# A change to a kernel

A Trainium2 kernel in Tile. Each change is traced through the code before it is run; then its result is given, and at the end why.

## The inputs

From the reference program:

~~~python
kernel_name = 'mk_sandwich_d1_jaxref_r4_2e9ffb'
_drawn_inputs = setup_inputs
def setup_inputs(seed: int=0):
    np.random.seed(seed)
    _w = jnp.asarray
    def _L0_attn_setup():
        import math
        import jax, jax.numpy as jnp
        import numpy as np
        N_HEADS = 16
        D_EMBED = 256
        key = jax.random.key(seed)
        ks = jax.random.split(key, 5)
        b, l, d = (2, 512, D_EMBED)
        return {'x': jax.random.normal(ks[0], (b, l, d), dtype=jnp.float32), 'w_in': jax.random.normal(ks[1], (3 * d, d), dtype=jnp.float32) * 0.02, 'b_in': jax.random.normal(ks[2], (3 * d,), dtype=jnp.float32) * 0.02, 'w_out': jax.random.normal(ks[3], (d, d), dtype=jnp.float32) * 0.02, 'b_out': jax.random.normal(ks[4], (d,), dtype=jnp.float32) * 0.02}
    _L0_attn_in = _L0_attn_setup()
    def _L0_ffn_setup():
        import jax, jax.numpy as jnp
        import numpy as np
        B, S, D, F, E, R = (4, 512, 256, 1024, 8, 4)
        key = jax.random.key(seed)
        ks = jax.random.split(key, 8)
        s_in = 1.0 / np.sqrt(D)
        s_ff = 1.0 / np.sqrt(F)
        return {'hidden_states': jax.random.normal(ks[0], (B, S, D), jnp.float32), 'gate_W': jax.random.normal(ks[1], (E, D), jnp.float32) * s_in, 'gate_b': jnp.zeros((E,), jnp.float32), 'wi_W': jax.random.normal(ks[2], (F, D), jnp.float32) * s_in, 'wi_b': jnp.zeros((F,), jnp.float32), 'wo_W': jax.random.normal(ks[3], (D, F), jnp.float32) * s_ff, 'wo_b': jnp.zeros((D,), jnp.float32), 'lora_A': jax.random.normal(ks[4], (E, R, D), jnp.float32) * s_in, 'lora_B': jax.random.normal(ks[5], (E, F, R), jnp.float32) * 0.02}
    _L0_ffn_in = _L0_ffn_setup()
    _d = {'L0_attn_x': _L0_attn_in['x'], 'L0_attn_w_in': _L0_attn_in['w_in'], 'L0_attn_b_in': _L0_attn_in['b_in'], 'L0_attn_w_out': _L0_attn_in['w_out'], 'L0_attn_b_out': _L0_attn_in['b_out'], 'L0_ffn_gate_W': _L0_ffn_in['gate_W'], 'L0_ffn_gate_b': _L0_ffn_in['gate_b'], 'L0_ffn_wi_W': _L0_ffn_in['wi_W'], 'L0_ffn_wi_b': _L0_ffn_in['wi_b'], 'L0_ffn_wo_W': _L0_ffn_in['wo_W'], 'L0_ffn_wo_b': _L0_ffn_in['wo_b'], 'L0_ffn_lora_A': _L0_ffn_in['lora_A'], 'L0_ffn_lora_B': _L0_ffn_in['lora_B']}
    _x0 = _d['L0_attn_x']
    _d['L0_attn_x'] = jax.random.normal(jax.random.fold_in(jax.random.key(seed), 1), (8, 512, 256), dtype=_x0.dtype)
    del _x0
    return _d
def setup_inputs(seed=0):
    import zlib
    import numpy as np
    out = dict(_drawn_inputs(seed))
    spreads = {'L0_ffn_gate_b': (0.0, 0.1), 'L0_ffn_wi_b': (0.0, 0.1), 'L0_ffn_wo_b': (0.0, 0.1)}
    factors = {}
    for name, (base, spread) in spreads.items():
        noise = np.random.default_rng([zlib.crc32(name.encode()), seed]).standard_normal(out[name].shape)
        drawn = base * np.exp(spread * noise) if base else spread * noise
        out[name] = jnp.asarray(drawn.astype(out[name].dtype))
    for name, factor in factors.items():
        out[name] = (out[name] * factor).astype(out[name].dtype)
    return out
~~~

## The kernel

This version passes the check below.

~~~python
from contextlib import ExitStack
import numpy as np
import concourse.bass as bass
import concourse.tile as tile
from concourse import mybir
from concourse._compat import with_exitstack
from concourse.masks import make_identity
F32 = mybir.dt.float32
AF = mybir.ActivationFunctionType
ALU = mybir.AluOpType
AX = mybir.AxisListType
P = 128
H = 16
HD = 16
NE = 8
R = 4
EPS = 1e-5
SCALE = 0.25
@with_exitstack
def kernel_body(
    ctx: ExitStack,
    tc: tile.TileContext,
    x: bass.AP,
    wqk: bass.AP,
    bqk: bass.AP,
    wv: bass.AP,
    bv: bass.AP,
    wout: bass.AP,
    bout: bass.AP,
    wga: bass.AP,
    gb: bass.AP,
    wi: bass.AP,
    wib: bass.AP,
    lb: bass.AP,
    wo: bass.AP,
    wob: bass.AP,
    out: bass.AP,
):
    nc = tc.nc
    B, L, D = x.shape
    NC = L // P
    ND = D // P
    NF = wi.shape[2] // P
    NG = H // 4
    const = ctx.enter_context(tc.tile_pool(name="const", bufs=1))
    io = ctx.enter_context(tc.tile_pool(name="io", bufs=3))
    work = ctx.enter_context(tc.tile_pool(name="work", bufs=2))
    small = ctx.enter_context(tc.tile_pool(name="small", bufs=3))
    ps_s = ctx.enter_context(tc.tile_pool(name="ps_s", bufs=3, space=bass.MemoryType.PSUM))
    ps_w = ctx.enter_context(tc.tile_pool(name="ps_w", bufs=2, space=bass.MemoryType.PSUM))
    xts = {}
    def load_x(b):
        xts[b] = io.tile([P, NC, D], F32, tag="xt", name=f"xt_{b}")
        nc.sync.dma_start(out=xts[b], in_=x[b].rearrange("(p c) d -> p c d", c=NC))
    load_x(0)
    def resident(name, src):
        t = const.tile(list(src.shape), F32, tag=name, name=name)
        nc.sync.dma_start(out=t, in_=src)
        return t
    def on_all_partitions(name, src):
        t = const.tile([P, src.shape[0]], F32, tag=name, name=name)
        nc.sync.dma_start(out=t, in_=src.partition_broadcast(P))
        return t
    wqk_sb = resident("wqk", wqk)
    bqk_sb = resident("bqk", bqk)
    wv_sb = resident("wv", wv)
    bv_sb = on_all_partitions("bv", bv)
    load_x(1)
    wout_sb = resident("wout", wout)
    bout_sb = on_all_partitions("bout", bout)
    wga_sb = resident("wga", wga)
    gb_sb = on_all_partitions("gb", gb)
    wi_sb = resident("wi", wi)
    wib_sb = resident("wib", wib)
    lb_sb = resident("lb", lb)
    wo_sb = resident("wo", wo)
    wob_sb = on_all_partitions("wob", wob)
    ident = const.tile([P, P], F32, tag="ident", name="ident")
    make_identity(nc, ident)
    mhalf = const.tile([P, NC], F32, tag="mhalf", name="mhalf")
    nc.gpsimd.memset(mhalf, -0.5)
    rank = const.tile([P, NE], F32, tag="rank", name="rank")
    for e in range(NE):
        nc.gpsimd.memset(rank[:, e : e + 1], float(NE - e))
    bq_sb = const.tile([P, NG], F32, tag="bq", name="bq")
    nc.vector.tensor_scalar_mul(bq_sb, bqk_sb[:, 0, :], SCALE)
    def over_tokens(v, n):
        return v.unsqueeze(1).to_broadcast([P, NC, n])
    def rstd_of(mv, name):
        rstd = small.tile([P, NC], F32, tag="rstd", name=name)
        nc.gpsimd.tensor_scalar(rstd, mv[:, :, 1], EPS, None, ALU.add)
        nc.gpsimd.tensor_tensor(rstd, rstd, mhalf, ALU.pow)
        return rstd
    def stats_of(src, c, st, mv):
        nc.vector.bn_stats(st[:, c, :], src[:, c, :])
        nc.vector.bn_aggr(mv[:, c, :], st[:, c, :])
    def others_first(n):
        for _ in range(n):
            yield
    def layernorm(src, name):
        st = small.tile([P, NC, nc.vector.BN_STATS_DIM], F32, tag="st", name=f"st_{name}")
        mv = small.tile([P, NC, nc.vector.BN_AGGR_DIM], F32, tag="mv", name=f"mv_{name}")
        for c in range(NC):
            stats_of(src, c, st, mv)
        yield
        rstd = rstd_of(mv, f"rstd_{name}")
        dst = work.tile([P, NC, D], F32, tag="ln", name=f"ln_{name}")
        for c in range(NC):
            nc.gpsimd.tensor_scalar(
                dst[:, c, :], src[:, c, :], mv[:, c, 0:1], rstd[:, c : c + 1],
                ALU.subtract, ALU.mult,
            )
        yield from others_first(4)
        return dst
    def transposed(src, name, tag):
        dst = work.tile([P, ND, L], F32, tag="T", name=f"{tag}_{name}")
        for dc in range(ND):
            ps = ps_w.tile([P, L], F32, tag="ps", name=f"pst_{tag}_{name}_{dc}")
            for c in range(NC):
                nc.tensor.transpose(
                    ps[:, c * P : (c + 1) * P], src[:, c, dc * P : (dc + 1) * P], ident
                )
            nc.vector.tensor_copy(dst[:, dc, :], ps)
            yield
        return dst
    def project(b, st):
        xn = yield from layernorm(xts[b], f"x_{b}")
        xnT = yield from transposed(xn, f"{b}", "xnT")
        qk = work.tile([P, 2, NG, L], F32, tag="qk", name=f"qk_{b}")
        for g in range(NG):
            for t in range(2):
                ps = ps_w.tile([P, L], F32, tag="ps", name=f"psqk_{b}_{g}_{t}")
                for dc in range(ND):
                    nc.tensor.matmul(
                        ps, wqk_sb[:, dc, t, g, :], xnT[:, dc, :],
                        start=(dc == 0), stop=(dc == ND - 1),
                    )
                nc.scalar.activation(
                    qk[:, t, g, :], ps, AF.Identity,
                    bias=(bq_sb[:, g : g + 1], bqk_sb[:, 1, g : g + 1])[t],
                    scale=(SCALE, 1.0)[t],
                )
                yield
        v = work.tile([P, NC, D], F32, tag="v", name=f"v_{b}")
        for c in range(NC):
            ps = ps_w.tile([P, L], F32, tag="ps", name=f"psv_{b}_{c}")
            for dc in range(ND):
                nc.tensor.matmul(
                    ps[:, :D], xnT[:, dc, c * P : (c + 1) * P], wv_sb[:, dc, :],
                    start=(dc == 0), stop=(dc == ND - 1),
                )
            nc.vector.tensor_add(v[:, c, :], ps[:, :D], bv_sb)
            yield
        st["qk"], st["v"] = qk, v
    def scores(b, st):
        qk = st["qk"]
        esum = work.tile([P, NC, H], F32, tag="esum", name=f"esum_{b}")
        for c in range(NC):
            for g in range(NG):
                for j in range(2):
                    sc = ps_s.tile([P, 2, L], F32, tag="sc", name=f"sc_{b}_{c}_{g}_{j}")
                    for i in range(2):
                        r0 = 32 * (2 * j + i)
                        nc.tensor.matmul(
                            sc[:, i, :],
                            qk[r0 : r0 + HD, 0, g, c * P : (c + 1) * P],
                            qk[r0 : r0 + HD, 1, g, :],
                            start=True, stop=True,
                        )
                    nmax = small.tile([P, 2], F32, tag="nmax", name=f"nmax_{b}_{c}_{g}_{j}")
                    nc.vector.tensor_reduce(nmax, sc, AX.X, ALU.max, negate=True)
                    for i in range(2):
                        h = 4 * g + 2 * j + i
                        nc.scalar.activation(
                            sc[:, i, :], sc[:, i, :], AF.Exp, bias=nmax[:, i : i + 1],
                            accum_out=esum[:, c, h : h + 1],
                        )
                    yield
        st["esum"] = esum
    def attend_and_feed(b, st):
        esum, v = st["esum"], st["v"]
        rden = small.tile([P, NC, H], F32, tag="rden", name=f"rden_{b}")
        nc.vector.reciprocal(rden, esum)
        asum = small.tile([P, NC, H], F32, tag="asum", name=f"asum_{b}")
        nc.vector.tensor_mul(asum, esum, rden)
        o = work.tile([P, NC, D], F32, tag="o", name=f"o_{b}")
        nc.gpsimd.tensor_tensor(
            o.rearrange("p c (h d) -> p (c h) d", d=HD),
            v.rearrange("p c (h d) -> p (c h) d", d=HD),
            asum.rearrange("p c h -> p (c h)").unsqueeze(2).to_broadcast([P, NC * H, HD]),
            ALU.mult,
        )
        yield from others_first(3)
        oT = yield from transposed(o, f"{b}", "oT")
        y = work.tile([P, NC, D], F32, tag="y", name=f"y_{b}")
        for c in range(NC):
            ps = ps_w.tile([P, L], F32, tag="ps", name=f"psy_{b}_{c}")
            for dc in range(ND):
                nc.tensor.matmul(
                    ps[:, :D], oT[:, dc, c * P : (c + 1) * P], wout_sb[:, dc, :],
                    start=(dc == 0), stop=(dc == ND - 1),
                )
            nc.vector.tensor_add(y[:, c, :], ps[:, :D], bout_sb)
            yield
        yn = yield from layernorm(y, f"y_{b}")
        x1 = work.tile([P, NC, D], F32, tag="x1", name=f"x1_{b}")
        nc.gpsimd.tensor_tensor(x1, xts.pop(b), yn, ALU.add)
        yield
        x2 = yield from layernorm(x1, f"x1_{b}")
        x2T = yield from transposed(x2, f"{b}", "x2T")
        psg = ps_w.tile([P, NC, NE + NE * R], F32, tag="ps", name=f"psg_{b}")
        for c in range(NC):
            for dc in range(ND):
                nc.tensor.matmul(
                    psg[:, c, :], x2T[:, dc, c * P : (c + 1) * P], wga_sb[:, dc, :],
                    start=(dc == 0), stop=(dc == ND - 1),
                )
        yield
        lg = small.tile([P, NC, NE], F32, tag="lg", name=f"lg_{b}")
        nc.vector.tensor_add(lg, psg[:, :, :NE], over_tokens(gb_sb, NE))
        best = small.tile([P, NC], F32, tag="best", name=f"best_{b}")
        nc.vector.tensor_reduce(best, lg, AX.X, ALU.max)
        nc.vector.tensor_tensor(
            lg, lg, best.unsqueeze(2).to_broadcast([P, NC, NE]), ALU.is_equal
        )
        nc.vector.tensor_mul(lg, lg, over_tokens(rank, NE))
        first = small.tile([P, NC], F32, tag="first", name=f"first_{b}")
        nc.vector.tensor_reduce(first, lg, AX.X, ALU.max)
        mask = small.tile([P, NC, NE], F32, tag="mask", name=f"mask_{b}")
        nc.vector.tensor_tensor(
            mask, lg, first.unsqueeze(2).to_broadcast([P, NC, NE]), ALU.is_equal
        )
        ax = small.tile([P, NC, NE * R], F32, tag="ax", name=f"ax_{b}")
        for c in range(NC):
            nc.vector.tensor_tensor(
                ax[:, c, :].rearrange("p (e r) -> p e r", r=R),
                psg[:, c, NE:].rearrange("p (e r) -> p e r", r=R),
                mask[:, c, :].unsqueeze(2).to_broadcast([P, NE, R]),
                ALU.mult,
            )
        yield from others_first(3)
        psa = ps_w.tile([P, L], F32, tag="ps", name=f"psa_{b}")
        for c in range(NC):
            nc.tensor.transpose(psa[: NE * R, c * P : (c + 1) * P], ax[:, c, :], ident)
        axT = work.tile([NE * R, L], F32, tag="axT", name=f"axT_{b}")
        nc.vector.tensor_copy(axT, psa[: NE * R, :])
        yield
        hT = work.tile([P, NF, L], F32, tag="hT", name=f"hT_{b}", bufs=1)
        for f in range(NF):
            ps = ps_w.tile([P, L], F32, tag="ps", name=f"psh_{b}_{f}")
            for dc in range(ND):
                nc.tensor.matmul(
                    ps, wi_sb[:, dc, f * P : (f + 1) * P], x2T[:, dc, :],
                    start=(dc == 0), stop=False,
                )
            nc.tensor.matmul(ps, lb_sb[:, f * P : (f + 1) * P], axT, start=False, stop=True)
            nc.scalar.activation(hT[:, f, :], ps, AF.Relu, bias=wib_sb[:, f : f + 1])
            yield
        z = work.tile([P, NC, D], F32, tag="z", name=f"z_{b}")
        for c in range(NC):
            ps = ps_w.tile([P, L], F32, tag="ps", name=f"psz_{b}_{c}")
            for f in range(NF):
                nc.tensor.matmul(
                    ps[:, :D], hT[:, f, c * P : (c + 1) * P], wo_sb[:, f, :],
                    start=(f == 0), stop=(f == NF - 1),
                )
            nc.vector.tensor_add(z[:, c, :], ps[:, :D], wob_sb)
            yield
        zn = yield from layernorm(z, f"z_{b}")
        res = io.tile([P, NC, D], F32, tag="res", name=f"res_{b}")
        nc.gpsimd.tensor_tensor(res, x1, zn, ALU.add)
        nc.sync.dma_start(out=out[b].rearrange("(p c) d -> p c d", c=NC), in_=res)
        yield
    state = [{} for _ in range(B)]
    for _ in project(0, state[0]):
        pass
    def beside(b):
        if b + 2 < B:
            load_x(b + 2)
        if b > 0:
            yield from attend_and_feed(b - 1, state[b - 1])
        if b + 1 < B:
            yield from project(b + 1, state[b + 1])
    for b in range(B):
        filler = beside(b)
        for _ in scores(b, state[b]):
            next(filler, None)
            next(filler, None)
        for _ in filler:
            pass
    for _ in attend_and_feed(B - 1, state[B - 1]):
        pass
def _k_major(w):
    n, k = w.shape
    return w.T.reshape(k // P, P, n).transpose(1, 0, 2)
def _laid_out(L0_attn_x, L0_attn_w_in, L0_attn_b_in, L0_attn_w_out, L0_attn_b_out,
              L0_ffn_gate_W, L0_ffn_gate_b, L0_ffn_wi_W, L0_ffn_wi_b, L0_ffn_wo_W, L0_ffn_wo_b,
              L0_ffn_lora_A, L0_ffn_lora_B):
    D = L0_attn_x.shape[-1]
    F = L0_ffn_wi_W.shape[0]
    w_in = L0_attn_w_in.reshape(H, 3, HD, D)
    b_in = L0_attn_b_in.reshape(H, 3, HD)
    wqk = np.zeros((2, H, 32, D), w_in.dtype)
    wqk[:, :, :HD] = w_in[:, :2].transpose(1, 0, 2, 3)
    bqk = np.zeros((2, H, 32), b_in.dtype)
    bqk[:, :, :HD] = b_in[:, :2].transpose(1, 0, 2)
    return {
        "x": L0_attn_x,
        "wqk": _k_major(wqk.reshape(-1, D)).reshape(P, D // P, 2, H // 4, P),
        "bqk": bqk.reshape(2, H // 4, P).transpose(2, 0, 1),
        "wv": _k_major(w_in[:, 2].reshape(-1, D)),
        "bv": b_in[:, 2].reshape(-1),
        "wout": _k_major(L0_attn_w_out),
        "bout": L0_attn_b_out,
        "wga": _k_major(np.concatenate([L0_ffn_gate_W, L0_ffn_lora_A.reshape(-1, D)])),
        "gb": L0_ffn_gate_b,
        "wi": _k_major(L0_ffn_wi_W),
        "wib": L0_ffn_wi_b.reshape(F // P, P).T,
        "lb": L0_ffn_lora_B.transpose(0, 2, 1).reshape(-1, F),
        "wo": _k_major(L0_ffn_wo_W),
        "wob": L0_ffn_wo_b,
    }
def kernel(**inputs):
    import concourse.bacc as bacc
    from concourse.bass_utils import run_bass_kernel_spmd
    nc = bacc.Bacc("TRN2", target_bir_lowering=False, num_devices=1)
    arrays, args = {}, []
    for name, a in _laid_out(**{k: np.asarray(v) for k, v in inputs.items()}).items():
        a = np.ascontiguousarray(a)
        arrays[f"in_{name}"] = a
        args.append(
            nc.dram_tensor(
                f"in_{name}", a.shape, mybir.dt.from_np(a.dtype), kind="ExternalInput"
            ).ap()
        )
    args.append(
        nc.dram_tensor("out", arrays["in_x"].shape, F32, kind="ExternalOutput").ap()
    )
    with tile.TileContext(nc) as tc:
        kernel_body(tc, *args)
    return run_bass_kernel_spmd(nc, [arrays], core_ids=[0]).results[0]["out"]
~~~

## The check

Each version is built for the chip and then run in the instruction-level simulator with its race detector on. The run must end, and the outputs must be finite and agree with the reference within bounds. A version can fail by a data race, a semaphore race, a deadlock, NaN or inf, wrong values, a read of memory that it has not written, or a refusal by the build. The simulator fills memory that was never written with NaN and refuses most reads of bytes that still belong to an earlier tile. Tile gives a tile its slot at its first write; tiles of one tag take their slots in the order in which the code first writes them, while other ready work may be reordered; a deadlock over slots is found when the kernel is built.

## Change 1, to the kernel above

~~~diff
--- before.py
+++ after.py
@@ -6,6 +6,7 @@
 from concourse._compat import with_exitstack
 from concourse.masks import make_identity
 F32 = mybir.dt.float32
+F32R = mybir.dt.float32r
 AF = mybir.ActivationFunctionType
 ALU = mybir.AluOpType
 AX = mybir.AxisListType
@@ -30,8 +31,8 @@
     wga: bass.AP,
     gb: bass.AP,
     wi: bass.AP,
-    wib: bass.AP,
     lb: bass.AP,
+    low: bass.AP,
     wo: bass.AP,
     wob: bass.AP,
     out: bass.AP,
@@ -40,41 +41,65 @@
     B, L, D = x.shape
     NC = L // P
     ND = D // P
-    NF = wi.shape[2] // P
-    NG = H // 4
+    F = wi.shape[2]
+    NF = F // P
+    NG = 2
+    NP = 4
+    GA = NE + NE * R
+    KL = lb.shape[0]
+    ER = NE * R
     const = ctx.enter_context(tc.tile_pool(name="const", bufs=1))
     io = ctx.enter_context(tc.tile_pool(name="io", bufs=3))
     work = ctx.enter_context(tc.tile_pool(name="work", bufs=2))
-    small = ctx.enter_context(tc.tile_pool(name="small", bufs=3))
+    small = ctx.enter_context(tc.tile_pool(name="small", bufs=2))
     ps_s = ctx.enter_context(tc.tile_pool(name="ps_s", bufs=3, space=bass.MemoryType.PSUM))
     ps_w = ctx.enter_context(tc.tile_pool(name="ps_w", bufs=2, space=bass.MemoryType.PSUM))
+    def f32(t):
+        return t.bitcast(F32)
     xts = {}
     def load_x(b):
         xts[b] = io.tile([P, NC, D], F32, tag="xt", name=f"xt_{b}")
         nc.sync.dma_start(out=xts[b], in_=x[b].rearrange("(p c) d -> p c d", c=NC))
-    load_x(0)
-    def resident(name, src):
-        t = const.tile(list(src.shape), F32, tag=name, name=name)
-        nc.sync.dma_start(out=t, in_=src)
-        return t
+    def split(hi, lo, src, eng):
+        if eng is nc.gpsimd:
+            eng.tensor_scalar(hi, src, 1.0, 0.0, ALU.mult, ALU.add)
+        else:
+            eng.tensor_copy(hi, src)
+        eng.tensor_tensor(lo, src, f32(hi), ALU.subtract)
+    def flat(t):
+        n = len(t.shape) - 1
+        if n == 1:
+            return t
+        names = "abcdef"[:n]
+        return t.rearrange(f"p {' '.join(names)} -> p ({' '.join(names)})")
+    def weight(name, src, eng, scale=None):
+        hi = const.tile(list(src.shape), F32R, tag=f"{name}h", name=f"{name}h")
+        lo = const.tile(list(src.shape), F32R, tag=f"{name}l", name=f"{name}l")
+        fs, fh, fl = flat(src), flat(hi), flat(lo)
+        n = fs.shape[1]
+        for i in range(0, n, 1024):
+            m = min(1024, n - i)
+            t = work.tile([P, 1024], F32, tag="tok", name=f"{name}_{i}")
+            nc.sync.dma_start(out=t[:, :m], in_=fs[:, i : i + m])
+            split(fh[:, i : i + m], fl[:, i : i + m], t[:, :m], eng)
+        return hi, lo
     def on_all_partitions(name, src):
         t = const.tile([P, src.shape[0]], F32, tag=name, name=name)
         nc.sync.dma_start(out=t, in_=src.partition_broadcast(P))
         return t
-    wqk_sb = resident("wqk", wqk)
-    bqk_sb = resident("bqk", bqk)
-    wv_sb = resident("wv", wv)
-    bv_sb = on_all_partitions("bv", bv)
-    load_x(1)
-    wout_sb = resident("wout", wout)
-    bout_sb = on_all_partitions("bout", bout)
-    wga_sb = resident("wga", wga)
-    gb_sb = on_all_partitions("gb", gb)
-    wi_sb = resident("wi", wi)
-    wib_sb = resident("wib", wib)
-    lb_sb = resident("lb", lb)
-    wo_sb = resident("wo", wo)
-    wob_sb = on_all_partitions("wob", wob)
+    load_x(0)
+    wqk_h = const.tile([P, ND, 2, NG, P], F32R, tag="wqkh", name="wqkh")
+    wqk_l = const.tile([P, ND, 2, NG, P], F32R, tag="wqkl", name="wqkl")
+    wqk_f = work.tile([P, ND, 2, NG, P], F32, tag="tok", name="wqk_f")
+    for dc in range(ND):
+        nc.sync.dma_start(out=wqk_f[:, dc], in_=wqk[:, dc])
+    bqk_sb = const.tile([P, 2, NG], F32, tag="bqk", name="bqk")
+    nc.sync.dma_start(out=bqk_sb, in_=bqk)
+    for dc in range(ND):
+        q_f, k_f = flat(wqk_f[:, dc, 0]), flat(wqk_f[:, dc, 1])
+        nc.vector.tensor_scalar(q_f, q_f, SCALE, None, ALU.mult)
+        split(flat(wqk_h[:, dc]), flat(wqk_l[:, dc]), flat(wqk_f[:, dc]), nc.vector)
+    nc.vector.tensor_scalar(bqk_sb[:, 0], bqk_sb[:, 0], SCALE, None, ALU.mult)
     ident = const.tile([P, P], F32, tag="ident", name="ident")
     make_identity(nc, ident)
     mhalf = const.tile([P, NC], F32, tag="mhalf", name="mhalf")
@@ -82,214 +107,368 @@
     rank = const.tile([P, NE], F32, tag="rank", name="rank")
     for e in range(NE):
         nc.gpsimd.memset(rank[:, e : e + 1], float(NE - e))
-    bq_sb = const.tile([P, NG], F32, tag="bq", name="bq")
-    nc.vector.tensor_scalar_mul(bq_sb, bqk_sb[:, 0, :], SCALE)
-    def over_tokens(v, n):
-        return v.unsqueeze(1).to_broadcast([P, NC, n])
-    def rstd_of(mv, name):
-        rstd = small.tile([P, NC], F32, tag="rstd", name=name)
-        nc.gpsimd.tensor_scalar(rstd, mv[:, :, 1], EPS, None, ALU.add)
-        nc.gpsimd.tensor_tensor(rstd, rstd, mhalf, ALU.pow)
-        return rstd
-    def stats_of(src, c, st, mv):
-        nc.vector.bn_stats(st[:, c, :], src[:, c, :])
-        nc.vector.bn_aggr(mv[:, c, :], st[:, c, :])
-    def others_first(n):
-        for _ in range(n):
-            yield
-    def layernorm(src, name):
+    wv_h, wv_l = weight("wv", wv, nc.gpsimd)
+    bv_sb = on_all_partitions("bv", bv)
+    load_x(1)
+    late = {}
+    def late_weights():
+        late["wout"] = weight("wout", wout, nc.gpsimd)
+        late["bout"] = on_all_partitions("bout", bout)
+        yield
+        t = work.tile([P, ND, GA], F32, tag="tok", name="wga_f")
+        nc.sync.dma_start(out=t, in_=wga)
+        wga_hl = const.tile([P, ND, 2, GA], F32R, tag="wga", name="wga")
+        nc.vector.tensor_copy(wga_hl[:, :, 0], t)
+        nc.vector.tensor_tensor(wga_hl[:, :, 1], t, f32(wga_hl[:, :, 0]), ALU.subtract)
+        late["wga"] = wga_hl
+        late["gb"] = on_all_partitions("gb", gb)
+        yield
+        t = work.tile([P, F], F32, tag="tok", name="lb_f")
+        nc.sync.dma_start(out=t[:KL], in_=lb)
+        low_sb = const.tile([P, 1], F32, tag="low", name="low")
+        nc.sync.dma_start(out=low_sb[:KL], in_=low)
+        lbs = const.tile([P, F], F32R, tag="lbs", name="lbs")
+        hi = work.tile([P, F], F32R, tag="ln", name="lb_h")
+        nc.vector.tensor_copy(hi[:KL], t[:KL])
+        nc.vector.scalar_tensor_tensor(
+            lbs[:KL], f32(hi[:KL]), low_sb[:KL], t[:KL], ALU.mult, ALU.add
+        )
+        late["lbs"] = lbs
+        yield
+        late["wi"] = weight("wi", wi, nc.gpsimd)
+        yield
+        late["wo"] = weight("wo", wo, nc.gpsimd)
+        late["wob"] = on_all_partitions("wob", wob)
+        yield
+    axs_sb = []
+    for i in range(2):
+        t = const.tile([P, L], F32R, tag=f"axs{i}", name=f"axs{i}")
+        nc.vector.memset(f32(t[3 * ER : 4 * ER]), 1.0)
+        axs_sb.append(t)
+    def split_ps(hi, lo, ps, how, bias=None, relu=False):
+        n = ps.shape[1]
+        func = AF.Relu if relu else AF.Identity
+        kw = {} if bias is None else {"bias": bias}
+        if how == "A":
+            nc.scalar.activation(hi, ps, func, **kw)
+            if relu:
+                nc.vector.scalar_tensor_tensor(lo, ps, 0.0, f32(hi), ALU.max, ALU.subtract)
+            elif bias is None:
+                nc.vector.tensor_tensor(lo, ps, f32(hi), ALU.subtract)
+            else:
+                nc.vector.scalar_tensor_tensor(lo, ps, bias, f32(hi), ALU.add, ALU.subtract)
+        else:
+            full = work.tile([P, L], F32, tag="full", name="full", bufs=3)
+            nc.scalar.activation(full[:, :n], ps, func, **kw)
+            nc.gpsimd.tensor_scalar(hi, full[:, :n], 1.0, 0.0, ALU.mult, ALU.add)
+            nc.gpsimd.tensor_tensor(lo, full[:, :n], f32(hi), ALU.subtract)
+    def layernorm(src, cs, name, tag="ln"):
+        n = len(cs)
         st = small.tile([P, NC, nc.vector.BN_STATS_DIM], F32, tag="st", name=f"st_{name}")
         mv = small.tile([P, NC, nc.vector.BN_AGGR_DIM], F32, tag="mv", name=f"mv_{name}")
-        for c in range(NC):
-            stats_of(src, c, st, mv)
-        yield
-        rstd = rstd_of(mv, f"rstd_{name}")
-        dst = work.tile([P, NC, D], F32, tag="ln", name=f"ln_{name}")
-        for c in range(NC):
+        for i, c in enumerate(cs):
+            nc.vector.bn_stats(st[:, i, :], src[:, c, :])
+            nc.vector.bn_aggr(mv[:, i, :], st[:, i, :])
+        yield
+        nr = small.tile([P, 2, NC], F32, tag="nr", name=f"nr_{name}")
+        nc.gpsimd.tensor_scalar(nr[:, 1, :n], mv[:, :n, 1], 1.0, EPS, ALU.mult, ALU.add)
+        nc.gpsimd.tensor_tensor(nr[:, 1, :n], nr[:, 1, :n], mhalf[:, :n], ALU.pow)
+        nc.gpsimd.tensor_scalar(nr[:, 0, :n], mv[:, :n, 0], -1.0, 0.0, ALU.mult, ALU.add)
+        dst = work.tile([P, NC, D], F32, tag=tag, name=f"ln_{name}")
+        for i, c in enumerate(cs):
             nc.gpsimd.tensor_scalar(
-                dst[:, c, :], src[:, c, :], mv[:, c, 0:1], rstd[:, c : c + 1],
-                ALU.subtract, ALU.mult,
-            )
-        yield from others_first(4)
+                dst[:, c, :], src[:, c, :], nr[:, 0, i : i + 1], nr[:, 1, i : i + 1],
+                ALU.add, ALU.mult,
+            )
+        yield
         return dst
-    def transposed(src, name, tag):
-        dst = work.tile([P, ND, L], F32, tag="T", name=f"{tag}_{name}")
+    def transposed(src, cs, dc, name):
+        ps = ps_w.tile([P, L], F32, tag="ps", name=f"pst_{name}_{dc}")
+        for i, c in enumerate(cs):
+            nc.tensor.transpose(
+                ps[:, i * P : (i + 1) * P], src[:, c, dc * P : (dc + 1) * P], ident
+            )
+        return ps[:, : len(cs) * P]
+    def three(ps, wh, wl, xh, xl, start=True, stop=True):
+        terms = [
+            (w, xx)
+            for k in range(len(wh))
+            for w, xx in ((wh[k], xh[k]), (wh[k], xl[k]), (wl[k], xh[k]))
+        ]
+        for i, (w, xx) in enumerate(terms):
+            nc.tensor.matmul(
+                ps, w, xx, start=start and i == 0, stop=stop and i == len(terms) - 1
+            )
+    state = [{} for _ in range(B)]
+    def project(b):
+        st = state[b]
+        allc = list(range(NC))
+        xn = yield from layernorm(xts[b], allc, f"x_{b}")
+        xh = work.tile([P, ND, L], F32R, tag="xnh", name=f"xnh_{b}", bufs=1)
+        xl = work.tile([P, ND, L], F32R, tag="xnl", name=f"xnl_{b}", bufs=1)
         for dc in range(ND):
-            ps = ps_w.tile([P, L], F32, tag="ps", name=f"pst_{tag}_{name}_{dc}")
-            for c in range(NC):
-                nc.tensor.transpose(
-                    ps[:, c * P : (c + 1) * P], src[:, c, dc * P : (dc + 1) * P], ident
-                )
-            nc.vector.tensor_copy(dst[:, dc, :], ps)
+            ps = transposed(xn, allc, dc, f"xn_{b}")
+            split_ps(xh[:, dc, :], xl[:, dc, :], ps, HOW["xn"])
             yield
-        return dst
-    def project(b, st):
-        xn = yield from layernorm(xts[b], f"x_{b}")
-        xnT = yield from transposed(xn, f"{b}", "xnT")
-        qk = work.tile([P, 2, NG, L], F32, tag="qk", name=f"qk_{b}")
+        xhs = [xh[:, dc, :] for dc in range(ND)]
+        xls = [xl[:, dc, :] for dc in range(ND)]
         for g in range(NG):
             for t in range(2):
                 ps = ps_w.tile([P, L], F32, tag="ps", name=f"psqk_{b}_{g}_{t}")
-                for dc in range(ND):
-                    nc.tensor.matmul(
-                        ps, wqk_sb[:, dc, t, g, :], xnT[:, dc, :],
-                        start=(dc == 0), stop=(dc == ND - 1),
-                    )
-                nc.scalar.activation(
-                    qk[:, t, g, :], ps, AF.Identity,
-                    bias=(bq_sb[:, g : g + 1], bqk_sb[:, 1, g : g + 1])[t],
-                    scale=(SCALE, 1.0)[t],
-                )
+                three(
+                    ps,
+                    [wqk_h[:, dc, t, g, :] for dc in range(ND)],
+                    [wqk_l[:, dc, t, g, :] for dc in range(ND)],
+                    xhs, xls,
+                )
+                hl = work.tile([P, 2, L], F32R, tag="hl", name=f"hl_{b}_{g}_{t}")
+                split_ps(
+                    hl[:, 0, :], hl[:, 1, :], ps, HOW["qk"], bias=bqk_sb[:, t, g : g + 1]
+                )
+                rows = work.tile([P, NP, L], F32R, tag="rows", name=f"rows_{b}_{g}_{t}", bufs=4)
+                for i in range(2 * NP):
+                    head = f32(hl[HD * i : HD * (i + 1)])
+                    for u in range(2):
+                        src = (head[:, u : u + 1, :].to_broadcast([HD, 2, L]), head)[t]
+                        r0 = 64 * (i % 2) + 32 * u
+                        nc.sync.dma_start(
+                            out=f32(rows[r0 : r0 + 32, i // 2, :]), in_=src
+                        )
+                st["qk"[t], g] = rows
                 yield
         v = work.tile([P, NC, D], F32, tag="v", name=f"v_{b}")
-        for c in range(NC):
-            ps = ps_w.tile([P, L], F32, tag="ps", name=f"psv_{b}_{c}")
-            for dc in range(ND):
-                nc.tensor.matmul(
-                    ps[:, :D], xnT[:, dc, c * P : (c + 1) * P], wv_sb[:, dc, :],
-                    start=(dc == 0), stop=(dc == ND - 1),
-                )
-            nc.vector.tensor_add(v[:, c, :], ps[:, :D], bv_sb)
-            yield
-        st["qk"], st["v"] = qk, v
-    def scores(b, st):
-        qk = st["qk"]
-        esum = work.tile([P, NC, H], F32, tag="esum", name=f"esum_{b}")
-        for c in range(NC):
-            for g in range(NG):
-                for j in range(2):
-                    sc = ps_s.tile([P, 2, L], F32, tag="sc", name=f"sc_{b}_{c}_{g}_{j}")
-                    for i in range(2):
-                        r0 = 32 * (2 * j + i)
-                        nc.tensor.matmul(
-                            sc[:, i, :],
-                            qk[r0 : r0 + HD, 0, g, c * P : (c + 1) * P],
-                            qk[r0 : r0 + HD, 1, g, :],
-                            start=True, stop=True,
-                        )
-                    nmax = small.tile([P, 2], F32, tag="nmax", name=f"nmax_{b}_{c}_{g}_{j}")
-                    nc.vector.tensor_reduce(nmax, sc, AX.X, ALU.max, negate=True)
-                    for i in range(2):
-                        h = 4 * g + 2 * j + i
-                        nc.scalar.activation(
-                            sc[:, i, :], sc[:, i, :], AF.Exp, bias=nmax[:, i : i + 1],
-                            accum_out=esum[:, c, h : h + 1],
-                        )
-                    yield
-        st["esum"] = esum
-    def attend_and_feed(b, st):
-        esum, v = st["esum"], st["v"]
-        rden = small.tile([P, NC, H], F32, tag="rden", name=f"rden_{b}")
-        nc.vector.reciprocal(rden, esum)
-        asum = small.tile([P, NC, H], F32, tag="asum", name=f"asum_{b}")
-        nc.vector.tensor_mul(asum, esum, rden)
-        o = work.tile([P, NC, D], F32, tag="o", name=f"o_{b}")
+        for c2 in range(NC // 2):
+            ps = ps_w.tile([P, 2, D], F32, tag="ps", name=f"psv_{b}_{c2}")
+            for i in range(2):
+                cols = slice((2 * c2 + i) * P, (2 * c2 + i + 1) * P)
+                three(
+                    ps[:, i, :],
+                    [a[:, cols] for a in xhs], [a[:, cols] for a in xls],
+                    [wv_h[:, dc, :] for dc in range(ND)], [wv_l[:, dc, :] for dc in range(ND)],
+                )
+                yield
+            nc.vector.tensor_tensor(
+                v[:, 2 * c2 : 2 * c2 + 2, :], ps,
+                bv_sb.unsqueeze(1).to_broadcast([P, 2, D]), ALU.add,
+            )
+        st["v"] = v
+    def scores(b, order):
+        st = state[b]
+        esum = st["esum"] = work.tile([P, NC, H], F32, tag="esum", name=f"esum_{b}")
+        for g, c in order:
+            q, k = st["q", g], st["k", g]
+            for j in range(NP):
+                sc = ps_s.tile([P, 2, L], F32, tag="sc", name=f"sc_{b}_{g}_{c}_{j}")
+                for e in range(2):
+                    r0 = 64 * e
+                    nc.tensor.matmul(
+                        sc[:, e, :],
+                        q[r0 : r0 + 64, j, c * P : (c + 1) * P],
+                        k[r0 : r0 + 64, j, :],
+                        start=True, stop=True,
+                    )
+                nmax = small.tile([P, 2], F32, tag="nmax", name=f"nmax_{b}_{g}_{c}_{j}", bufs=6)
+                nc.vector.tensor_reduce(nmax, sc, AX.X, ALU.max, negate=True)
+                for e in range(2):
+                    h = 8 * g + 2 * j + e
+                    nc.scalar.activation(
+                        sc[:, e, :], sc[:, e, :], AF.Exp, bias=nmax[:, e : e + 1],
+                        accum_out=esum[:, c, h : h + 1],
+                    )
+                yield
+    def attend_and_feed(b, cs):
+        st = state[b]
+        n = len(cs)
+        c0, c1 = cs[0], cs[-1] + 1
+        name = f"{b}_{c0}"
+        esum, v = st["esum"][:, c0:c1, :], st["v"][:, c0:c1, :]
+        asum = small.tile([P, NC, H], F32, tag="asum", name=f"asum_{name}")[:, :n, :]
+        nc.vector.reciprocal(asum, esum)
+        nc.vector.tensor_mul(asum, esum, asum)
+        o = work.tile([P, NC, D], F32, tag="tok", name=f"o_{name}")[:, :n, :]
         nc.gpsimd.tensor_tensor(
             o.rearrange("p c (h d) -> p (c h) d", d=HD),
             v.rearrange("p c (h d) -> p (c h) d", d=HD),
-            asum.rearrange("p c h -> p (c h)").unsqueeze(2).to_broadcast([P, NC * H, HD]),
+            asum.rearrange("p c h -> p (c h)").unsqueeze(2).to_broadcast([P, n * H, HD]),
             ALU.mult,
         )
-        yield from others_first(3)
-        oT = yield from transposed(o, f"{b}", "oT")
-        y = work.tile([P, NC, D], F32, tag="y", name=f"y_{b}")
-        for c in range(NC):
-            ps = ps_w.tile([P, L], F32, tag="ps", name=f"psy_{b}_{c}")
+        yield
+        oh = work.tile([P, ND, L], F32R, tag="oh", name=f"oh_{name}", bufs=1)
+        ol = work.tile([P, ND, L], F32R, tag="ol", name=f"ol_{name}", bufs=1)
+        rel = list(range(n))
+        for dc in range(ND):
+            ps = transposed(o, rel, dc, f"o_{name}")
+            split_ps(oh[:, dc, : n * P], ol[:, dc, : n * P], ps, HOW["o"])
+            yield
+        wout_h, wout_l = late["wout"]
+        y = work.tile([P, NC, D], F32, tag="tok", name=f"y_{name}")
+        for c2 in range(n // 2):
+            ps = ps_w.tile([P, 2, D], F32, tag="ps", name=f"psy_{name}_{c2}")
+            for i in range(2):
+                cols = slice((2 * c2 + i) * P, (2 * c2 + i + 1) * P)
+                three(
+                    ps[:, i, :],
+                    [oh[:, dc, cols] for dc in range(ND)],
+                    [ol[:, dc, cols] for dc in range(ND)],
+                    [wout_h[:, dc, :] for dc in range(ND)],
+                    [wout_l[:, dc, :] for dc in range(ND)],
+                )
+                yield
+            nc.vector.tensor_tensor(
+                y[:, 2 * c2 : 2 * c2 + 2, :], ps,
+                late["bout"].unsqueeze(1).to_broadcast([P, 2, D]), ALU.add,
+            )
+        yn = yield from layernorm(y, rel, f"y_{name}")
+        x1 = work.tile([P, NC, D], F32, tag="x1", name=f"x1_{name}")
+        nc.gpsimd.tensor_tensor(x1[:, :n], xts[b][:, c0:c1], yn[:, :n], ALU.add)
+        yield
+        x2 = yield from layernorm(x1, rel, f"x1_{name}")
+        xh = work.tile([P, ND, L], F32R, tag="x2h", name=f"x2h_{name}", bufs=1)
+        xl = work.tile([P, ND, L], F32R, tag="x2l", name=f"x2l_{name}", bufs=1)
+        for dc in range(ND):
+            ps = transposed(x2, rel, dc, f"x2_{name}")
+            split_ps(xh[:, dc, : n * P], xl[:, dc, : n * P], ps, HOW["x2"])
+            yield
+        wga_hl = late["wga"]
+        psg = ps_w.tile([P, NC, 2, GA], F32, tag="ps", name=f"psg_{name}")
+        for c in range(n):
+            cols = slice(c * P, (c + 1) * P)
             for dc in range(ND):
                 nc.tensor.matmul(
-                    ps[:, :D], oT[:, dc, c * P : (c + 1) * P], wout_sb[:, dc, :],
-                    start=(dc == 0), stop=(dc == ND - 1),
-                )
-            nc.vector.tensor_add(y[:, c, :], ps[:, :D], bout_sb)
-            yield
-        yn = yield from layernorm(y, f"y_{b}")
-        x1 = work.tile([P, NC, D], F32, tag="x1", name=f"x1_{b}")
-        nc.gpsimd.tensor_tensor(x1, xts.pop(b), yn, ALU.add)
-        yield
-        x2 = yield from layernorm(x1, f"x1_{b}")
-        x2T = yield from transposed(x2, f"{b}", "x2T")
-        psg = ps_w.tile([P, NC, NE + NE * R], F32, tag="ps", name=f"psg_{b}")
-        for c in range(NC):
-            for dc in range(ND):
+                    psg[:, c], xh[:, dc, cols], wga_hl[:, dc], start=(dc == 0), stop=False
+                )
                 nc.tensor.matmul(
-                    psg[:, c, :], x2T[:, dc, c * P : (c + 1) * P], wga_sb[:, dc, :],
-                    start=(dc == 0), stop=(dc == ND - 1),
-                )
-        yield
-        lg = small.tile([P, NC, NE], F32, tag="lg", name=f"lg_{b}")
-        nc.vector.tensor_add(lg, psg[:, :, :NE], over_tokens(gb_sb, NE))
-        best = small.tile([P, NC], F32, tag="best", name=f"best_{b}")
+                    psg[:, c, 0], xl[:, dc, cols], wga_hl[:, dc, 0],
+                    start=False, stop=(dc == ND - 1),
+                )
+        yield
+        ga = small.tile([P, NC, GA], F32, tag="ga", name=f"ga_{name}")[:, :n]
+        nc.vector.tensor_reduce(ga, psg[:, :n].rearrange("p c t m -> p c m t"), AX.X, ALU.add)
+        lg = small.tile([P, NC, NE], F32, tag="lg", name=f"lg_{name}")[:, :n]
+        nc.vector.tensor_add(
+            lg, ga[:, :, :NE], late["gb"].unsqueeze(1).to_broadcast([P, n, NE])
+        )
+        best = small.tile([P, NC], F32, tag="best", name=f"best_{name}")[:, :n]
         nc.vector.tensor_reduce(best, lg, AX.X, ALU.max)
         nc.vector.tensor_tensor(
-            lg, lg, best.unsqueeze(2).to_broadcast([P, NC, NE]), ALU.is_equal
-        )
-        nc.vector.tensor_mul(lg, lg, over_tokens(rank, NE))
-        first = small.tile([P, NC], F32, tag="first", name=f"first_{b}")
+            lg, lg, best.unsqueeze(2).to_broadcast([P, n, NE]), ALU.is_equal
+        )
+        nc.vector.tensor_mul(lg, lg, rank.unsqueeze(1).to_broadcast([P, n, NE]))
+        first = small.tile([P, NC], F32, tag="first", name=f"first_{name}")[:, :n]
         nc.vector.tensor_reduce(first, lg, AX.X, ALU.max)
-        mask = small.tile([P, NC, NE], F32, tag="mask", name=f"mask_{b}")
         nc.vector.tensor_tensor(
-            mask, lg, first.unsqueeze(2).to_broadcast([P, NC, NE]), ALU.is_equal
-        )
-        ax = small.tile([P, NC, NE * R], F32, tag="ax", name=f"ax_{b}")
-        for c in range(NC):
+            lg, lg, first.unsqueeze(2).to_broadcast([P, n, NE]), ALU.is_equal
+        )
+        ax = small.tile([P, NC, ER], F32, tag="ax", name=f"ax_{name}")[:, :n]
+        nc.vector.tensor_tensor(
+            ax.rearrange("p c (e r) -> p c e r", r=R),
+            ga[:, :, NE:].rearrange("p c (e r) -> p c e r", r=R),
+            lg.unsqueeze(3).to_broadcast([P, n, NE, R]),
+            ALU.mult,
+        )
+        ax3 = small.tile([P, NC, 3, ER], F32R, tag="ax3", name=f"ax3_{name}", bufs=2)[:, :n]
+        nc.vector.tensor_copy(ax3[:, :, 0], ax)
+        nc.vector.tensor_copy(ax3[:, :, 1], ax)
+        nc.vector.tensor_tensor(ax3[:, :, 2], ax, f32(ax3[:, :, 0]), ALU.subtract)
+        yield
+        psa = ps_w.tile([P, L], F32, tag="ps", name=f"psa_{name}")
+        for c in range(n):
+            nc.tensor.transpose(
+                psa[: 3 * ER, c * P : (c + 1) * P],
+                f32(ax3[:, c]).rearrange("p t m -> p (t m)"), ident,
+            )
+        axs = axs_sb[b % 2]
+        nc.scalar.activation(axs[: 3 * ER, : n * P], psa[: 3 * ER, : n * P], AF.Copy)
+        yield
+        (wi_h, wi_l), (wo_h, wo_l), lbs = late["wi"], late["wo"], late["lbs"]
+        z = work.tile([P, NC, D], F32, tag="tok", name=f"z_{name}")
+        for half in range(n // 2):
+            toks = slice(half * 2 * P, (half + 1) * 2 * P)
+            hh, hl = [], []
+            for f2 in range(NF // 2):
+                ps = ps_w.tile([P, 2, 2 * P], F32, tag="ps", name=f"psh_{name}_{half}_{f2}")
+                for i in range(2):
+                    fs = slice((2 * f2 + i) * P, (2 * f2 + i + 1) * P)
+                    three(
+                        ps[:, i, :],
+                        [wi_h[:, dc, fs] for dc in range(ND)],
+                        [wi_l[:, dc, fs] for dc in range(ND)],
+                        [xh[:, dc, toks] for dc in range(ND)],
+                        [xl[:, dc, toks] for dc in range(ND)],
+                        stop=False,
+                    )
+                    nc.tensor.matmul(
+                        ps[:, i, :], lbs[:KL, fs], axs[:KL, toks], start=False, stop=True
+                    )
+                    yield
+                a = work.tile([P, 2, 2 * P], F32R, tag="hTh", name=f"hTh_{name}_{half}_{f2}", bufs=5)
+                c = work.tile([P, 2, 2 * P], F32R, tag="hTl", name=f"hTl_{name}_{half}_{f2}", bufs=5)
+                split_ps(
+                    a.rearrange("p i t -> p (i t)"), c.rearrange("p i t -> p (i t)"),
+                    ps.rearrange("p i t -> p (i t)"), HOW["h"], relu=True,
+                )
+                for i in range(2):
+                    hh.append(a[:, i])
+                    hl.append(c[:, i])
+            yield
+            ps = ps_w.tile([P, 2, D], F32, tag="ps", name=f"psz_{name}_{half}")
+            for i in range(2):
+                cols = slice(i * P, (i + 1) * P)
+                for f0 in range(0, NF, 2):
+                    three(
+                        ps[:, i, :],
+                        [hh[f][:, cols] for f in range(f0, f0 + 2)],
+                        [hl[f][:, cols] for f in range(f0, f0 + 2)],
+                        [wo_h[:, f, :] for f in range(f0, f0 + 2)],
+                        [wo_l[:, f, :] for f in range(f0, f0 + 2)],
+                        start=(f0 == 0), stop=(f0 == NF - 2),
+                    )
+                    yield
             nc.vector.tensor_tensor(
-                ax[:, c, :].rearrange("p (e r) -> p e r", r=R),
-                psg[:, c, NE:].rearrange("p (e r) -> p e r", r=R),
-                mask[:, c, :].unsqueeze(2).to_broadcast([P, NE, R]),
-                ALU.mult,
-            )
-        yield from others_first(3)
-        psa = ps_w.tile([P, L], F32, tag="ps", name=f"psa_{b}")
-        for c in range(NC):
-            nc.tensor.transpose(psa[: NE * R, c * P : (c + 1) * P], ax[:, c, :], ident)
-        axT = work.tile([NE * R, L], F32, tag="axT", name=f"axT_{b}")
-        nc.vector.tensor_copy(axT, psa[: NE * R, :])
-        yield
-        hT = work.tile([P, NF, L], F32, tag="hT", name=f"hT_{b}", bufs=1)
-        for f in range(NF):
-            ps = ps_w.tile([P, L], F32, tag="ps", name=f"psh_{b}_{f}")
-            for dc in range(ND):
-                nc.tensor.matmul(
-                    ps, wi_sb[:, dc, f * P : (f + 1) * P], x2T[:, dc, :],
-                    start=(dc == 0), stop=False,
-                )
-            nc.tensor.matmul(ps, lb_sb[:, f * P : (f + 1) * P], axT, start=False, stop=True)
-            nc.scalar.activation(hT[:, f, :], ps, AF.Relu, bias=wib_sb[:, f : f + 1])
-            yield
-        z = work.tile([P, NC, D], F32, tag="z", name=f"z_{b}")
-        for c in range(NC):
-            ps = ps_w.tile([P, L], F32, tag="ps", name=f"psz_{b}_{c}")
-            for f in range(NF):
-                nc.tensor.matmul(
-                    ps[:, :D], hT[:, f, c * P : (c + 1) * P], wo_sb[:, f, :],
-                    start=(f == 0), stop=(f == NF - 1),
-                )
-            nc.vector.tensor_add(z[:, c, :], ps[:, :D], wob_sb)
-            yield
-        zn = yield from layernorm(z, f"z_{b}")
-        res = io.tile([P, NC, D], F32, tag="res", name=f"res_{b}")
-        nc.gpsimd.tensor_tensor(res, x1, zn, ALU.add)
-        nc.sync.dma_start(out=out[b].rearrange("(p c) d -> p c d", c=NC), in_=res)
-        yield
-    state = [{} for _ in range(B)]
-    for _ in project(0, state[0]):
+                z[:, 2 * half : 2 * half + 2, :], ps,
+                late["wob"].unsqueeze(1).to_broadcast([P, 2, D]), ALU.add,
+            )
+        zn = yield from layernorm(z, rel, f"z_{name}")
+        res = work.tile([P, NC, D], F32, tag="res", name=f"res_{name}", bufs=1)
+        nc.gpsimd.tensor_tensor(res[:, :n], x1[:, :n], zn[:, :n], ALU.add)
+        nc.sync.dma_start(
+            out=out[b].rearrange("(p c) d -> p c d", c=NC)[:, c0:c1], in_=res[:, :n]
+        )
+        yield
+    for _ in project(0):
         pass
     def beside(b):
         if b + 2 < B:
             load_x(b + 2)
+        if b == 0:
+            yield from late_weights()
+        if b + 1 < B:
+            yield from project(b + 1)
         if b > 0:
-            yield from attend_and_feed(b - 1, state[b - 1])
-        if b + 1 < B:
-            yield from project(b + 1, state[b + 1])
+            yield from attend_and_feed(b - 1, list(range(NC)))
+    def run(steps, filler, ratio):
+        owed = 0.0
+        for _ in steps:
+            owed += ratio
+            while owed >= 1:
+                owed -= 1
+                next(filler, None)
     for b in range(B):
         filler = beside(b)
-        for _ in scores(b, state[b]):
-            next(filler, None)
-            next(filler, None)
+        if b < B - 1:
+            run(scores(b, [(g, c) for g in range(NG) for c in range(NC)]), filler, RATIO)
+        else:
+            run(scores(b, [(g, c) for g in range(NG) for c in range(2)]), filler, 2 * RATIO)
+            for _ in filler:
+                pass
+            filler = attend_and_feed(b, [0, 1])
+            run(scores(b, [(g, c) for g in range(NG) for c in range(2, 4)]), filler, RATIO)
         for _ in filler:
             pass
-    for _ in attend_and_feed(B - 1, state[B - 1]):
+    for _ in attend_and_feed(B - 1, [2, 3]):
         pass
+HOW = {"xn": "A", "qk": "B", "o": "B", "x2": "A", "h": "B"}
+RATIO = 2.0
 def _k_major(w):
     n, k = w.shape
     return w.T.reshape(k // P, P, n).transpose(1, 0, 2)
@@ -300,14 +479,16 @@
     F = L0_ffn_wi_W.shape[0]
     w_in = L0_attn_w_in.reshape(H, 3, HD, D)
     b_in = L0_attn_b_in.reshape(H, 3, HD)
-    wqk = np.zeros((2, H, 32, D), w_in.dtype)
-    wqk[:, :, :HD] = w_in[:, :2].transpose(1, 0, 2, 3)
-    bqk = np.zeros((2, H, 32), b_in.dtype)
-    bqk[:, :, :HD] = b_in[:, :2].transpose(1, 0, 2)
+    wqk = w_in[:, :2].swapaxes(0, 1)
+    bqk = b_in[:, :2].swapaxes(0, 1).reshape(2, 2, P)
+    lb = L0_ffn_lora_B.transpose(0, 2, 1).reshape(-1, F)
+    low = np.zeros((3 * NE * R + 2, 1), np.float32)
+    low[NE * R : 2 * NE * R] = -1
+    low[-1] = -1
     return {
         "x": L0_attn_x,
-        "wqk": _k_major(wqk.reshape(-1, D)).reshape(P, D // P, 2, H // 4, P),
-        "bqk": bqk.reshape(2, H // 4, P).transpose(2, 0, 1),
+        "wqk": _k_major(wqk.reshape(-1, D)).reshape(P, D // P, 2, 2, P),
+        "bqk": bqk.transpose(2, 0, 1),
         "wv": _k_major(w_in[:, 2].reshape(-1, D)),
         "bv": b_in[:, 2].reshape(-1),
         "wout": _k_major(L0_attn_w_out),
@@ -315,8 +496,8 @@
         "wga": _k_major(np.concatenate([L0_ffn_gate_W, L0_ffn_lora_A.reshape(-1, D)])),
         "gb": L0_ffn_gate_b,
         "wi": _k_major(L0_ffn_wi_W),
-        "wib": L0_ffn_wi_b.reshape(F // P, P).T,
-        "lb": L0_ffn_lora_B.transpose(0, 2, 1).reshape(-1, F),
+        "lb": np.concatenate([lb, lb, lb, L0_ffn_wi_b[None], L0_ffn_wi_b[None]]),
+        "low": low,
         "wo": _k_major(L0_ffn_wo_W),
         "wob": L0_ffn_wo_b,
     }
~~~

### Trace

1. The diff by hunk.
 - Signature and constants: `wib` goes, `low` arrives; `NG = 2`, `NP = 4`, `GA = 40`, `KL = 98`, `ER = 32`; `small` has 2 bufs.
 - Weights become F32R hi/lo pairs staged through tag `tok`; `late_weights` runs in the filler of b=0; `axs0/axs1` are constant tiles.
 - `split_ps`, `layernorm`, `transposed`, `three`: tags `full`, `nr`, `ln`, `ps`.
 - `project`: tags `xnh`, `xnl`, `hl`, `rows` (4 slots), `v`; 16 DMAs fill each `rows` tile.
 - `scores(b, order)`: tags `sc`, `nmax`, `esum`.
 - `attend_and_feed(b, cs)`: a list of chunks; tags `tok`, `oh`, `ol`, `x1`, `x2h`, `x2l`, `ga`, `ax3`, `hTh`, `hTl`, `res`.
 - Driver: project now precedes attend; the last batch splits scores into c 0,1 and c 2,3.
 - Host layout: unpadded `wqk`, stacked `lb`, `low`.

2. SBUF space, bytes per partition with 32-byte padding.
 - const: wqk 8192, bqk+ident+mhalf+rank 608, wv 4096, bv 1024, wout 4096, bout 1024, wga 640, gb+low 64, lbs 4096, wi 16384, wo 16384, wob 1024, axs 4096: 61728.
 - io: 3 × 4096 = 12288.
 - work: tok 8192, ln 8192, xnh+xnl 8192, hl 8192, rows 32768, v 8192, esum 512, oh+ol 8192, x1 8192, x2h+x2l 8192, hTh+hTl 20480, full 6144, res 4096: 129536.
 - small: 2 × 3296 + 192 = 6784.
 - Sum 210336. The Trainium skill's SBUF page leaves about 208 KiB after the descriptor scratch, so about 2,500 bytes remain. Tight, but it fits.

3. PSUM: `ps_s` is 3 × 2 banks, `ps_w` 2 × 1 bank, total 8. `psg` is 4·2·40·4 = 1280 bytes, in one bank. Does the start at c=1 spoil c=0? The skill's PSUM page says a first matmul clears bits over the whole bank but not data; c=0 has had its last accumulation by then. `psv`, `psy`, `psh` and `psz` likewise finish i=0 before starting i=1.

4. The `rows` layout. For q, u=0 broadcasts the hi part and u=1 the lo part, each to row pairs 2p, 2p+1; for k the pairs are (hi, lo). Over 64 rows the product is (qh+ql)(kh+kl). Head i=2j+e sits at partition 64e, slice j; the reader uses `r0 = 64 * e` and `h = 8 * g + 2 * j + e`, which agree. Whether the builder accepts `[32, L]` against `[16, 2, L]` in one DMA is not decided by the printed lines; the element counts match.

5. Lora and bias rows. `low` is 0 for rows 0–31, -1 for 32–63, 0 for 64–96, -1 for 97, so `lbs` holds hi, lo, hi, bias hi, bias lo. `axs` holds ax hi, ax hi, ax lo, then ones from partition 96 set by `memset(f32(t[3 * ER : 4 * ER]), 1.0)`. All 98 rows are written, and the values pair correctly.

6. Slots with project before attend. At b=1, `v_2` needs the slot of `v_0`, whose last reader is `o` in attend(0), coded later. Does `o` need anything held up behind `v_2`? It needs `esum_0`, an `asum` slot and a `tok` slot, none of them from `ps`. It can be reordered ahead, so no slot cycle appears. `rows` of b+1 wait for scores(b), which uses only `sc`, `nmax` and `esum`; those need no later `ps` tile. `hTh` has 5 slots for 4 live tiles.

7. Engines: GpSimd reads only `full` and other SBUF tiles, never PSUM. The ACT and DVE splits of `xn` and `x2` read one PSUM tensor each, with a data dependency through `hi` between the two engines.

8. The driver at the last batch, b=7. First call: `run(scores(b, [(g, c) for g in range(NG) for c in range(2)]), ...)`. Inside, `esum = st["esum"] = work.tile(... tag="esum" ...)` makes tile A; all 16 heads of c=0,1 are accumulated into A.

9. Then `filler = attend_and_feed(b, [0, 1])` only creates a generator; its body has not run. The second `run(scores(b, ... range(2, 4)))` starts a new `scores` generator. Does it keep A? Its body again runs `esum = st["esum"] = work.tile(...)`: a new tile B replaces A in `state[7]`. Its first step writes `esum[:, 2, 0:1]` and `[:, 2, 1:2]` of B and yields. Only then does `run` reach `next(filler, None)`, with `owed` = 2.

10. The filler now executes `esum, v = st["esum"][:, c0:c1, :], ...` with c0=0, c1=2, so it takes B[:, 0:2, :]. Who writes those bytes under B? The second `scores` writes only c=2 and c=3; nothing writes c=0 or 1 of B. `nc.vector.reciprocal(asum, esum)` therefore reads unwritten elements of B. A, with the right sums, is never read.

11. What do those bytes hold? `esum` has two slots. A took the slot of `esum_5`, and B takes that of `esum_6` once attend(6) has read it. B's c 0,1 region still carries an earlier tile's sums. These would be finite, and e·(1/e) is about 1, so values alone might hide it. The check refuses most reads of bytes that still belong to an earlier tile. Both the unwritten reading and the stale reading lead to the same class.

12. The rest of the last batch: attend(7, [2, 3]) takes B[:, 2:4], fully written by the second scores call. Batches 0–6 call `scores` once with all c, so each reads its own complete `esum`.

13. Weighing: the DMA shape form and the about 2,500 spare bytes are only uncertainties. The read of B[:, 0:2, :] is certain on every schedule, since the Python order fixes which tile is named. Forecast: the run is refused at batch 7's reciprocal for reading memory its tile never wrote.

Verdict before the run: it reads memory that it has not written, or goes out of bounds (chance of passing: 4 in 100).

### Result

The version read memory that it had not written, or went out of bounds.

~~~text
RuntimeError: Attempt to read data for sbuf tensor esum_7_6391 (id: 825) accessed memory that's potentially conflicting with
  - esum_6_4991 (line 257, id: 648)
~~~

## Trying a fix

Steps 9 to 11 found this. `esum_7_6391` (id 825) is the second `esum` tile of batch 7, read at chunks 0 and 1; `esum_6_4991` (id 648), the owner that line 257 belongs to, is the earlier tile whose bytes still lie there. Both `scores` calls must share one tile.

~~~diff
--- before.py
+++ after.py
@@ -255,5 +255,7 @@
     def scores(b, order):
         st = state[b]
-        esum = st["esum"] = work.tile([P, NC, H], F32, tag="esum", name=f"esum_{b}")
+        if "esum" not in st:
+            st["esum"] = work.tile([P, NC, H], F32, tag="esum", name=f"esum_{b}")
+        esum = st["esum"]
         for g, c in order:
             q, k = st["q", g], st["k", g]
~~~

Batch 7 now fills chunks 0 and 1 of one tile in the first call and chunks 2 and 3 in the second, so each `attend_and_feed` reads written sums. One tile fewer is allocated and the space total stays. The tile lives longer, but no later `esum` tile waits for its slot. The remaining risk is a hidden fault in the two-chunk tail or in values, since the first run stopped before any comparison. Chance of passing: 91 in 100.

The patched version passed the check.

The run confirms that one shared `esum` tile closes the refusal and that no further fault stops the simulator; the patched version was not run on a chip. The patch cures the fault, because batch 7's filler now reads the sums computed for it. It adds no ordering beyond the data's own and gives up no part of the change. Allocating the tile once per batch in the driver, before the first `scores` call, would also do.

## Why change 1 failed

The rule is that most reads through a tile, this reciprocal's of `esum` among them, may not touch bytes that still belong to an earlier tile; it comes from the message and the stated check.

On a chip (not run) the slot has held only finite `esum` sums, each at least about 1 because the maximum is subtracted. `asum` is `esum` times its reciprocal, so it is about 1 anyway: by the code, only the checker objects. The passing kernel called `scores` once per batch, which protected the allocation inside it.

The trace in hindsight. Steps 9 and 10 decided it and hold. Step 11 named the previous owner of the slot, which the message confirms.

Two doubts were left open: the narrow space, and the row DMAs pairing `[32, L]` with `[16, 2, L]`. The repair touches neither and the patched version passes, so both are settled for the build and simulator.

To carry over. When a generator that allocates its result tile is split into two calls for one batch, check that the second call does not replace the tile the first filled, and which tile a lazily started consumer looks up.
